# A change to a kernel

A Trainium2 kernel in raw Bass. Each change is traced through the code before it is run; then its result is given, and at the end why.

## The inputs

The reference program's inputs, by name, type and shape:

~~~text
x: float32 [12500, 128]
src: int32 [212500]
dst: int32 [212500]
edge_type_8: int32 [212500]
L0_gnn_w1: float32 [8, 128, 128]
L0_gnn_sl1: float32 [128, 128]
L0_gnn_b1: float32 [128]
L0_gnn_w2: float32 [8, 128, 128]
L0_gnn_sl2: float32 [128, 128]
L0_gnn_b2: float32 [128]
L1_gnn_W1: float32 [128, 128]
L1_gnn_b1: float32 [128]
L1_gnn_W2: float32 [128, 128]
L1_gnn_b2: float32 [128]
~~~

## The kernel

This version passes the check below. Parts that the changes do not touch are left out, as marked.

~~~python
import concourse.bass as bass
from concourse import mybir
from contextlib import ExitStack
F32 = mybir.dt.float32
I32 = mybir.dt.int32
BF16 = mybir.dt.bfloat16
U8 = mybir.dt.uint8
ALU = mybir.AluOpType
ACT = mybir.ActivationFunctionType
AX = mybir.AxisListType
P = 128
D = 128
# ... lines 13 to 16 left out
KG = 7
# ... lines 18 to 20 left out
RING = 8
PAIR = 2
PR = RING // PAIR
PT = PAIR * KG
# ... lines 25 to 29 left out
NG = NT // KG
IT = NG // RING
# ... lines 32 to 36 left out
    def of(self, h):
        return self.tiles[h - self.at * PAIR]
FULL = Part(0, [KG] * RING)
LEFT = Part(0, [min(KG, TILES - g * KG) for g in range(IT * RING, NG)])
LEFT_PARTS = [Part(0, LEFT.tiles[:PAIR]), Part(1, LEFT.tiles[PAIR:])]
ENDS = len(LEFT.pairs)
NGP = NG // PAIR
OFFS = 16
assert NT % KG == 0 and min(LEFT.tiles) > 0 and NG % PAIR == 0 and RING % PAIR == 0 and PR % BUFS == 0
assert LEFT.groups % PAIR == 0 and BUFS < ENDS < PR and PAIR == BUFS and PT <= OFFS
CH = 512
CB = CH // P
NCH = -(-N // CH)
LASTN = N - (NCH - 1) * CH
LASTB = -(-LASTN // P)
NB = (NCH - 1) * CB + LASTB
NPAD = NB * P
assert LASTB == 2
ACC = NPAD + GN
NODE_BITS = 5
NODES = 1 << NODE_BITS
COLS = GN // NODES + 1
SPOTS = COLS * NODES
DEG_COLS = NPAD // NODES
assert CH % NODES == 0 and NPAD % NODES == 0
DEG_PARTS = 4
DEG_ROWS = DEG_COLS // DEG_PARTS
assert DEG_COLS % DEG_PARTS == 0 and DEG_ROWS <= P
OWN = (UN - 2, UN - 1)
# ... lines 66 to 73 stand in the diff
HEAD = (NCH - 1) * CH
EARLY = [0, PT, PT + KG]
TURN = PR - 1
assert LEFT_PARTS[1].at + len(LEFT_PARTS[1].pairs) == TURN and max(EARLY) <= PT + KG
class Chain:
    def __init__(self, eng, sem, base):
        self.eng, self.sem, self.base, self.n = eng, sem, base, 0
    def then(self, ins):
        ins.then_inc(self.sem, 1)
        self.n += 1
        self.eng.wait_ge(self.sem, self.base + self.n)
def gate(eng, passed):
    eng.sem_inc(passed, 1)
def bc_last(ap, n):
    return ap.unsqueeze(len(ap.shape)).broadcast_to([*ap.shape, n])
def build(nc, x, src, dst, rel, w1, sl1, b1, w2, sl2, b2, gw1, gb1, gw2, gb2, out):
    with ExitStack() as top:
        def sb(name, shape, dt=F32):
            return top.enter_context(nc.sbuf_tensor(name, shape, dt))
        def scratch(name, *shape):
            return nc.dram_tensor(name, shape, F32, kind="Internal").ap()
        x1_d, part_d, h_d = (scratch(n, NPAD, D) for n in ("x1_d", "part_d", "h_d"))
        dinv_d = scratch("dinv_d", NPAD)
        own_d = nc.dram_tensor("own_d", (IT + 1, len(OWN), P), I32, kind="Internal").ap()
        c = Shared()
        c.W = [sb("w1s", [P, NREL, D]), sb("w2s", [P, NREL, D])]
        c.SL = [sb("sl1s", [P, D]), sb("sl2s", [P, D])]
        c.B = [sb("b1s", [P, 1]), sb("b2s", [P, 1])]
        c.GW = [sb("gw1s", [P, D]), sb("gw2s", [P, D])]
        c.GB = [sb("gb1s", [P, 1]), sb("gb2s", [P, D])]
# ... lines 104 to 110 left out
        c.idx = sb("idx", [P, UN], I32)
# ... lines 112 to 117 left out
        c.off_i = sb("off_i", [1, NGP, OFFS], I32)
# ... lines 119 to 125 left out
        c.acc = sb("acc", [P, ACC])
# ... lines 127 to 133 left out
        loads = [(c.W[0], w1.rearrange("r i o -> i r o")), (c.W[1], w2.rearrange("r i o -> i r o")),
                 (c.SL[0], sl1), (c.SL[1], sl2), (c.GW[0], gw1), (c.GW[1], gw2),
                 (c.B[0], b1.rearrange("(p a) -> p a", a=1)), (c.B[1], b2.rearrange("(p a) -> p a", a=1)),
                 (c.GB[0], gb1.rearrange("(p a) -> p a", a=1)), (c.GB[1], gb2.partition_broadcast(P))]
# ... lines 138 to 177 left out
class Shared:
    pass
# ... lines 180 to 182 left out
class Blocks:
    def __init__(self, nc, ctx):
        def sb(name, shape, dt=F32):
            return ctx.enter_context(nc.sbuf_tensor(f"b_{name}", shape, dt))
        self.spot = sb("spot", [P, NT])
        self.gs_low, self.gs_block, self.gb_i = sb("gs_low", [P, NG], I32), sb("gs_block", [P, NG]), sb("gb_i", [1, NG], I32)
class Early:
    BATCH = CB
    def __init__(self, nc, top, c):
# ... lines 192 to 194 left out
        self.idx, self.src, self.kept = sb("idx", [P, max(EARLY)], I32), sb("src", [P, max(EARLY)]), sb("kept", [P, max(EARLY)])
# ... lines 196 to 199 left out
        self.hots = [c.acc[:, b * w:(b + 1) * w].rearrange("p (a e) -> p a e", a=LASTB) for b in range(2)]
        self.chunk = c.acc[:, 2 * w:2 * w + LASTB * D].rearrange("p (a f) -> p a f", a=LASTB)
# ... lines 202 to 207 left out
    def of(self, g):
        tiles = range(EARLY[g.turns])
        return [tiles[t:t + self.BATCH] for t in tiles[::self.BATCH]], sum(-(-n // self.BATCH) for n in EARLY[:g.turns])
# ... lines 211 to 213 left out
    def pe(self, pe, g):
        batches, before = self.of(g)
# ... lines 216 to 224 left out
        pe.wait_ge(self.chunk_in, 16 * g.turns)
# ... lines 226 to 237 left out
    def dve(self, dve, g):
        batches, before = self.of(g)
# ... lines 240 to 250 left out
        for b, tiles in enumerate(batches):
            dve.wait_ge(self.found, before + b + 1)
            for j, t in enumerate(tiles):
# ... lines 254 to 256 left out
                ins = dve.scalar_tensor_tensor(row, row, self.kept[:, t:t + 1], self.found_ps[b % 2][:, j * P:(j + 1) * P],
                                               ALU.mult, ALU.add)
# ... lines 259 to 261 left out
    def zero(self, act, g, zeroed):
        batches, before = self.of(g)
        zero(act, self.c, self.c.acc[:, self.used:]).then_inc(zeroed, 1)
        act.wait_ge(self.fixed, before + len(batches))
        zero(act, self.c, self.c.acc[:, 0:self.used]).then_inc(zeroed, 1)
class Prologue:
    def __init__(self, nc, ctx, c, early, blocks, edges, loads):
        def sb(name, shape, dt=F32):
            return ctx.enter_context(nc.sbuf_tensor(f"p_{name}", shape, dt))
        def sem(name):
            return c.top.enter_context(nc.semaphore(f"p_{name}"))
        self.nc, self.c, self.early, self.blocks, self.edges, self.loads = nc, c, early, blocks, edges, loads
        w = NTB * P
        part = [c.acc[0:TB, i * w:(i + 1) * w] for i in range(6)]
# ... lines 276 to 278 left out
        assert 6 * w <= ACC and UN * P <= E
# ... lines 280 to 287 left out
        (self.padded, self.consts, self.ident, self.weights_in, self.early_in, self.early_turned, self.dve_cast,
         self.act_cast, self.tiles, self.turned, self.node_src_out, self.lo_hi_rel_out, self.steps, self.zeroed,
         self.ready, self.iota_in, self.own_moved) = (
            sem(n) for n in ("padded", "consts", "ident", "weights_in", "early_in", "early_turned", "dve_cast",
                             "act_cast", "tiles", "turned", "node_src_out", "lo_hi_rel_out", "steps", "zeroed",
                             "ready", "iota_in", "own_moved"))
        self.raw_in = [sem(f"raw_in{n}") for n in range(3)]
# ... lines 295 to 300 left out
        before = (NTB - 1) * TB
# ... lines 302 to 316 left out
        for to, of in self.loads:
# ... lines 318 to 339 left out
    def pe(self, pe, idx_ready):
# ... lines 341 to 362 left out
        pe.wait_ge(idx_ready, PR)
# ... lines 364 to 386 left out
    def act(self, act):
# ... lines 388 to 390 left out
        for m in range(self.BANKS):
            act.wait_ge(self.turned, m + 1)
            self.place(act.copy, c.node, 0, m).then_inc(self.node_src_out, 1)
        act.wait_ge(self.raw_in[self.REL], 48)
        act.copy(self.rawf[self.REL], self.raw[self.REL]).then_inc(self.act_cast, 1)
        act.wait_ge(self.raw_in[self.SRC], 48)
        act.copy(self.rawf[self.SRC], self.raw[self.SRC]).then_inc(self.act_cast, 1)
        for m in range(self.BANKS):
            act.wait_ge(self.turned, 4 * self.BANKS + m + 1)
            self.place(act.copy, c.src_i, 0, m).then_inc(self.node_src_out, 1)
# ... lines 401 to 403 left out
        zero(act, c, c.acc[:, :]).then_inc(self.zeroed, 1)
        act.wait_ge(self.own_moved, 48)
        act.wait_ge(self.ready, 1)
    def dve(self, dve, t, g):
# ... lines 408 to 413 left out
        dve.tensor_copy(c.idx[:, :], c.psum[self.EARLY_BANK][:, 0:UN]).then_inc(g.idx_ready, PR)
# ... lines 415 to 422 left out
        ch = Chain(dve, self.steps, 0)
# ... lines 424 to 431 left out
        for m in range(self.BANKS):
            dve.wait_ge(self.turned, 2 * self.BANKS + m + 1)
            bank, n = self.bank(m, 0)
            assert n * TB % KG == 0
# ... lines 436 to 445 left out
        node_blocks(dve, c, ch, c.glo, self.blocks)
# ... lines 447 to 451 left out
        ch.then(dve.scalar_tensor_tensor(c.key[:, :], t[1][:, :], float(NREL), c.relf[:, :], ALU.mult, ALU.add))
# ... lines 453 to 467 left out
        ch.then(dve.tensor_scalar(sp[:, 3:4], sp[:, 2:3], 1.0, None, ALU.add))
# ... lines 469 to 471 left out
        ch.then(dve.tensor_scalar(sp[:, 5:6], sp[:, 3:4], float(GN // TN), -1.0, ALU.mult, ALU.add))
        ch.then(dve.tensor_tensor(sp[:, 5:6], sp[:, 5:6], sp[:, 4:5], ALU.mult))
        ch.then(dve.tensor_scalar(sp[:, 2:3], sp[:, 5:6], 1.0, None, ALU.add))
# ... lines 475 to 480 left out
        ch.then(dve.tensor_scalar(c.rounds_i[:, :], sp[0:1, 2:4], sp[0:1, 6:7], None, ALU.add))
# ... lines 482 to 485 left out
        dve.sem_inc(self.ready, 1)
def by_group(a):
    return a[:, :].rearrange("p (g k) -> p g k", k=KG)
def zero(act, c, ap):
    return act.copy(ap, c.zeros_bf[0:ap.shape[0], 0:1].broadcast_to([*ap.shape]))
def window_columns(dve, c, ch, gs, start, t2):
    gsb = bc_last(gs[:, :], KG)
    ch.then(dve.scalar_tensor_tensor(by_group(t2), gsb, float(GN - TN), by_group(start), ALU.add, ALU.min))
    ch.then(dve.tensor_scalar(c.gs8[:, :], gs[0:1, :], float(NREL), None, ALU.mult))
    by_pair = lambda ap: ap.rearrange("o (p j) -> o p j", j=PAIR)
    ch.then(dve.scalar_tensor_tensor(
        c.off_i[:, :, 0:PT].rearrange("o p (j k) -> o p j k", k=KG),
# ... lines 498 to 508 left out
def windows(dve, c, ch, t, blocks):
    t1, t2 = t
    n = ch.n
    ch.then(dve.tensor_scalar(c.gs[:, :], c.glo[:, :], c.step_g[:, 0:1], None, ALU.add))
    if blocks:
        spot = blocks.spot
        node_blocks(dve, c, ch, c.gs, blocks)
# ... lines 516 to 518 left out
        ch.then(dve.scalar_tensor_tensor(spot[:, :], spot[:, :], 1.0, t2[:, :], ALU.add, ALU.mult))
        ch.then(dve.tensor_scalar(c.carry[:, :], c.step_t[:, :], FAR, -1.0, ALU.mult, ALU.add))
        ch.then(dve.tensor_scalar(spot[:, :], spot[:, :], c.carry[:, 0:1], None, ALU.add))
    ch.then(dve.tensor_tensor(by_group(t1), by_group(c.lo_b), bc_last(c.gs[:, :], KG), ALU.max))
    ch.then(dve.tensor_scalar(t1[:, :], t1[:, :], c.step_t[:, 0:1], None, ALU.add))
    window_columns(dve, c, ch, c.gs, t1, t2)
    ch.then(dve.tensor_tensor(t1[:, :], c.node[:, :], t1[:, :], ALU.is_ge))
    ch.then(dve.scalar_tensor_tensor(t2[:, :], t2[:, :], float(NREL), c.relf[:, :], ALU.mult, ALU.add))
    ch.then(dve.scalar_tensor_tensor(t2[:, :], t2[:, :], 1.0, t1[:, :], ALU.add, ALU.mult))
    ch.then(dve.tensor_scalar(c.key[:, :], t2[:, :], -1.0, None, ALU.add))
    ch.then(dve.tensor_scalar(c.step_t[:, :], c.step_t[:, :], float(TN), None, ALU.add))
    ch.then(dve.tensor_scalar(c.carry[:, :], c.step_t[:, :], float(GN), float(GN), ALU.is_ge, ALU.mult))
    ch.then(dve.tensor_tensor(c.step_t[:, :], c.step_t[:, :], c.carry[:, :], ALU.subtract))
    ch.then(dve.tensor_tensor(c.step_g[:, :], c.step_g[:, :], c.carry[:, :], ALU.add))
    assert ch.n - n == window_steps(blocks)
def window_steps(blocks):
    return 28 if blocks else 16
FAR = 1048576.0
class Chunk:
    def __init__(self, q, k, m, s=0, b=CB):
# ... lines 539 to 541 left out
        self.free = m + 1 - s
        self.cols = bass.ds(k * CH, self.n)
        self.blocks = bass.ds(k * CB, b)
# ... lines 545 to 574 left out
class Gathers:
    def __init__(self, nc, top, c, tag, table, which, turns, incs, then):
        def sem(name):
            return top.enter_context(nc.semaphore(f"{tag}_{name}"))
        self.c, self.table, self.which, self.incs = c, table, which, incs
        self.most = N // GN + 2 if which else 4 * (N // GN + 1) + 1
        self.turns, self.then = turns, then
        self.landed = [sem(f"landed{h}") for h in range(RING + PAIR)]
        assert [s.num - self.landed[0].num for s in self.landed] == list(range(RING + PAIR))
        self.own = [[sem(f"own{o}_{b}") for b in range(OWN_SEMS)] for o in range(len(OWN))]
        assert [s.num - self.landed[-1].num for own in self.own for s in own] == list(range(1, len(OWN) * OWN_SEMS + 1))
        self.list_in = [sem(f"list_in{o}") for o in range(len(OWN))]
        self.cleared = sem("cleared")
        self.idx_ready = sem("idx_ready")
        self.summed = sem("summed")
    def place(self, s):
        p, t = divmod(s, PT)
        return (p + self.turns * TURN) % PR * PT + t
    def start(self, pe):
        pe.sem_inc(self.summed, self.incs * PR)
    def pairs_summed(self, q, i, p):
        return q * (self.incs * NGP) + (i * (self.incs * PR) + self.incs * (p + 1))
    def cols(self, p):
        return self.c.idx[:, p * PT:(p + 1) * PT]
    def hand_over(self, act, rounds):
        act.wait_ge(self.idx_ready, rounds * ((IT + 1) * PR) + PR)
        act.sem_inc(self.then.idx_ready, PR)
    def begin(self, eng):
        if self.turns:
            eng.wait_ge(self.c.over, self.turns)
            gate(eng, self.c.passed)
    def take(self, act, p, q, i):
        act.wait_ge(self.idx_ready, (q * (IT + 1) + i - 1) * PR + p + 1)
# ... lines 608 to 613 stand in the diff
        then, tiles = self.then, EARLY[self.then.turns]
        last, free = TURN, IT
        if tiles > PT:
            last, free = 0, IT + 1
        pool.wait_ge(self.summed, rounds * (self.incs * NGP) + self.incs * (free * PR + last + 1 - NGP))
        pool.wait_ge(stored, rounds * NCH)
        gate(pool, self.c.passed)
        for t in range(tiles):
            pool.indirect_dma_start(
                out=self.c.rows[:, then.place(t), :], out_offset=None, in_=then.table[0:HEAD, :],
                in_offset=bass.IndirectOffsetOnAxis(ap=self.c.early.idx[:, t:t + 1], axis=0)
            ).then_inc(then.landed[t // KG], 16)
    def run(self, pool, ready, stored):
        def iteration(q, i, part, skip=0, first=False):
            for p in part.pairs:
                if (p + 1) * PT <= skip:
                    continue
                pool.wait_ge(self.idx_ready, (q * (IT + 1) + i) * PR + p + 1)
                gate(pool, self.c.passed)
                for h in range(p * PAIR, (p + 1) * PAIR):
                    for k in range(part.of(h)):
                        s, slot = h * KG + k, h if k < halves(part, h) else RING + h % PAIR
                        if s < skip or (part is FULL and s in (OWN[:BY_ACT] if first else OWN)):
                            continue
                        pool.indirect_dma_start(
                            out=self.c.rows[:, self.place(s), :], out_offset=None, in_=self.table[:, :],
                            in_offset=bass.IndirectOffsetOnAxis(ap=self.c.idx[:, s:s + 1], axis=0)
                        ).then_inc(self.landed[slot], 16)
        def one_round(q, skip=0):
# ... lines 643 to 647 left out
        pool.sem_inc(self.cleared, 1)
        for own in self.own[BY_ACT]:
            pool.sem_inc(own, 1)
        one_round(0, EARLY[self.turns])
# ... lines 652 to 655 left out
        with pool.If(rounds > 1):
            with pool.Fori(1, rounds) as q:
                pool.wait_ge(self.summed, q * (self.incs * NGP) + self.incs * PR)
# ... lines 659 to 661 left out
                pool.sem_clear(range(self.landed[0].num, self.own[-1][-1].num + 1))
                pool.sem_inc(self.cleared, 1)
                for own in self.own[BY_ACT]:
                    pool.sem_inc(own, 1)
                one_round(q)
        pool.end_ifs()
        if self.then is not None:
            self.early(pool, rounds, stored)
    def fetch_list(self, eng, o, i):
        eng.dma_start(self.c.list_i[o][0:1, :], self.c.own_d[bass.ds(i, 1), o, :]).then_inc(self.list_in[o], 16)
    def own_free(self, eng, o, q, i):
        eng.wait_ge(self.summed, self.pairs_summed(q, i, OWN[o] // PT))
# ... lines 674 to 677 left out
    def load_own(self, nc, eng, o, lists):
        c = self.c
        to, table = c.rows[:, self.place(OWN[o]), :].bitcast(U8), self.table.bitcast(U8).rearrange("n b -> (n b)")
        for first in [n * LIST for n in lists]:
            _, starts = nc.values_load_multi_w_load_instructions(
                c.list_i[o][0:1, first:first + LIST], engines=bass.OrderedEngineSet([eng.engine]),
                min_val=0, max_val=(N - 1) * ROW, skip_runtime_bounds_check_because="nodes of the graph")
            for row, start in enumerate(starts, first):
                eng.dma_start(to[row:row + 1, :], table[bass.ds(start, ROW)].unsqueeze(0)
                              ).then_inc(self.own[o][row // (P // OWN_SEMS)], 16)
    def wait_rows(self, pe, part, h, i, k):
        tiles, half = part.of(h), halves(part, h)
        assert OWN == (UN - 2, UN - 1)
        if part is FULL and h == RING - 1:
# ... lines 692 to 696 left out
            if by == BY_SYNC:
                for own in self.own[by]:
                    pe.wait_ge(own, i * rows + rows)
            elif by == BY_ACT:
                for own in self.own[by]:
                    pe.wait_ge(own, i * rows + 1)
# ... lines 703 to 706 left out
def relational_sum(nc, ctx, c, tag, g, W, tail, prologue, early):
    def sb(name, shape, dt=F32):
        return ctx.enter_context(nc.sbuf_tensor(f"{tag}_{name}", shape, dt))
    def sem(name):
        return c.top.enter_context(nc.semaphore(f"{tag}_{name}"))
    most, summed = g.most, g.summed
    S = sb("S", [P, BUFS, PT, TK])
# ... lines 714 to 717 left out
    hot = sb("hot", [P, BUFS, PT, SPOTS], BF16) if counts else None
    placed = sb("placed", [P, BUFS, PAIR, SPOTS], BF16) if counts else None
    hot_ready = sem("hot_ready")
    agg_out = sem("agg_out")
    mixed = sem("mixed")
    added = sem("added")
    counted = sem("counted")
    tallied = sem("tallied")
    steps, table_steps = sem("steps"), sem("table_steps")
    zeroed, zeros = prologue.zeroed if prologue else sem("zeroed"), 2
    agg_ps, mix_ps, cnt_ps = c.psum[0:2], c.psum[2], c.psum[5][0:NODES, 0:PAIR * COLS]
    NIT = IT + ENDS
    blocks = prologue and prologue.blocks
    def sync(sync):
# ... lines 732 to 738 left out
        sync.sem_inc(c.over, 1)
    def scalar(act):
# ... lines 741 to 747 left out
        with act.Fori(0, rounds) as q:
# ... lines 749 to 751 left out
            by_chunk(act, c, q, iteration, tail.act_early, tail.act_late)
            g.list_there(act, BY_ACT, q, IT)
# ... lines 754 to 756 left out
    def gpsimd(pool):
        if prologue:
            prologue.pool(pool)
        g.run(pool, prologue and prologue.ready, tail.stored)
    def tensor(pe):
        g.begin(pe)
        g.start(pe)
        pe.sem_inc(mixed, 1)
# ... lines 765 to 770 left out
        with pe.Fori(0, rounds) as q:
            pe.wait_ge(hot_ready, q * NGP + 1)
            pe.wait_ge(g.cleared, q + 1)
            gate(pe, c.passed)
            def iteration(i, part):
                n = pe.snap(q * NG + i * RING)
                np = pe.snap(q * NGP + i * PR)
# ... lines 778 to 784 left out
                for p in part.pairs:
                    pb = p % BUFS
                    _, offs = nc.values_load_multi_w_load_instructions(
                        c.off_i[0:1, bass.ds(i * PR + p, 1), :], engines=bass.OrderedEngineSet([pe.engine]),
                        min_val=0, max_val=(GN - TN) * NREL, skip_runtime_bounds_check_because="clamped on the chip")
                    for j in range(PAIR):
# ... lines 791 to 811 left out
                        mm.then_inc(summed, 1)
# ... lines 813 to 817 left out
    def vector(dve):
        g.begin(dve)
        dve.sem_inc(added, 1)
        dve.sem_inc(agg_out, BUFS)
        dve.sem_inc(tallied, 1)
# ... lines 823 to 834 left out
        def one_hot(p, q, i, ch):
            b = p % BUFS
            at = bass.ds(i * UN + p * PT, PT)
            dve.wait_ge(summed, g.pairs_summed(q, i, p - BUFS + PR))
            if counts:
                ch.then(dve.tensor_tensor(hot[:, b, :, :], spots.unsqueeze(1).broadcast_to([P, PT, SPOTS]),
                                          bc_last(blocks.spot[:, at], SPOTS), ALU.is_equal))
                with nc.allow_low_precision("counts of at most KG"):
                    dve.tensor_reduce(placed[:, b, :, :], hot[:, b, :, :].rearrange("p (j k) n -> p j n k", k=KG), AX.X,
                                      ALU.add)
            dve.tensor_tensor(S[:, b, :, :], c.iota[:, :].unsqueeze(1).broadcast_to([P, PT, TK]),
# ... lines 846 to 848 left out
        def ahead(part, p):
            return part is FULL or p + BUFS < ENDS
        def part_steps(part):
            adds = part.groups - 1 if part is FULL else len(part.pairs) * (PAIR - 1)
            return (len(part.pairs) + sum(ahead(part, p) for p in part.pairs) if counts else 0) + adds
        left_steps = [part_steps(part) for part in LEFT_PARTS]
        round_steps = first_steps + IT * part_steps(FULL) + sum(left_steps)
        with dve.Fori(0, rounds) as q:
            with dve.If(rounds > 1):
                windows(dve, c, Chain(dve, table_steps, q * window_steps(blocks) + 2), t, blocks)
                gate(dve, c.passed)
            dve.end_ifs()
            ch = Chain(dve, steps, q * round_steps)
# ... lines 862 to 865 left out
            def iteration(i, part):
                np = dve.snap(q * NGP + i * PR)
                before = left_steps[0] if part is LEFT_PARTS[1] else 0
                ch = Chain(dve, steps, q * round_steps + (i * part_steps(FULL) + (first_steps + before)))
# ... lines 870 to 875 left out
                def add(at, starts):
                    dve.wait_ge(mixed, q * NIT + i + (at + 2))
                    for j, start in enumerate(starts):
                        window = c.acc[:, bass.ds(start, GN)]
                        ins = dve.tensor_tensor(window, window, mix_ps[:, j * GN:(j + 1) * GN], ALU.add)
# ... lines 881 to 883 left out
                    dve.wait_ge(added, q * NIT + i + (at + 2))
                blocks_at = load(blocks.gb_i, DEG_COLS) if counts else None
                starts = load(c.gs_i, NPAD) if part is not FULL else None
                n = dve.snap(q * NG + i * RING)
                dve.wait_ge(mixed, q * NIT + i + 1)
                for p in part.pairs:
                    first = (p - part.at) * PAIR
                    for h in range(p * PAIR, (p + 1) * PAIR):
                        dve.wait_ge(summed, n + (h + 1 + RING))
                        dve.tensor_copy(agg[:, h, :, :], agg_ps[h % BUFS][:, :].rearrange("p (n r) -> p n r", r=NREL)
                                        ).then_inc(agg_out, 1)
                    if counts:
                        dve.wait_ge(counted, np + (p + 1))
                        for j in range(PAIR):
                            window = c.found[:, bass.ds(blocks_at[first + j], COLS)]
                            ins = dve.tensor_tensor(window, window, cnt_ps[:, j * COLS:(j + 1) * COLS], ALU.add)
                            if j < PAIR - 1:
                                ch.then(ins)
                        ins.then_inc(tallied, 1)
                    if ahead(part, p):
                        one_hot((p + BUFS) % PR, q, i + (p + BUFS) // PR, ch)
                    if part is not FULL:
                        add(p, starts[first:first + PAIR])
                if part is FULL:
                    add(0, load(c.gs_i, NPAD))
                gate(dve, c.passed)
                assert ch.n == part_steps(part)
            by_chunk(dve, c, q, iteration, tail.dve_early, tail.dve_late)
# ... lines 912 to 931 stand in the diff
    def sb(name, shape, dt=F32):
        return ctx.enter_context(nc.sbuf_tensor(f"{tag}_{name}", shape, dt))
    def sem(name):
        return c.top.enter_context(nc.semaphore(f"{tag}_{name}"))
    most, summed = g.most, g.summed
    S = sb("S", [P, BUFS, PT, GN])
    hot_ready = sem("hot_ready")
    added = sem("added")
    steps, table_steps, zeroed = sem("steps"), sem("table_steps"), sem("zeroed")
    sum_ps = c.psum[0:2]
    def sync(sync):
        g.begin(sync)
        early.sync(sync, g)
        tail.start_sync(sync)
        rows_and_chunks(nc, sync, c, g, tail, rounds_of(sync, c, 1, most))
    def scalar(act):
        g.begin(act)
        early.zero(act, g, zeroed)
        rounds = rounds_of(act, c, 1, most)
        with act.Fori(0, rounds) as q:
            def iteration(i, part):
                if part is FULL:
                    indices_and_own(nc, act, g, q, i)
            by_chunk(act, c, q, iteration, tail.act_early, tail.act_late)
            g.list_there(act, BY_ACT, q, IT)
            g.again(act, q)
        tail.end_act(act, rounds)
    def gpsimd(pool):
        g.run(pool, None, None)
    def tensor(pe):
# ... lines 962 to 965 left out
        with pe.Fori(0, rounds) as q:
            pe.wait_ge(g.cleared, q + 1)
            gate(pe, c.passed)
            def iteration(i, part):
                np = pe.snap(q * NGP + i * PR)
                for p in part.pairs:
# ... lines 972 to 981 left out
                    mm.then_inc(summed, 1)
            by_chunk(pe, c, q, iteration, tail.pe_early, tail.pe_late)
    def vector(dve):
        g.begin(dve)
        dve.sem_inc(added, BUFS)
# ... lines 987 to 991 left out
        def one_hot(p, q, i):
            dve.wait_ge(summed, g.pairs_summed(q, i, p - BUFS + PR))
            dve.tensor_tensor(
                S[:, p % BUFS, :, :], c.iota[:, 0:GN].unsqueeze(1).broadcast_to([P, PT, GN]),
                bc_last(c.key[:, bass.ds(i * UN + p * PT, PT)], GN), ALU.is_equal).then_inc(hot_ready, 1)
        per_table = 4
        with dve.Fori(0, rounds) as q:
            ch = Chain(dve, table_steps, q * per_table + 1)
            ch.then(dve.tensor_scalar(c.gs[:, :], c.glo[:, :], c.step_g[:, 0:1], None, ALU.add))
            ch.then(dve.tensor_scalar(c.gs_i[:, :], c.gs[0:1, :], float(NPAD), None, ALU.min))
            ch.then(dve.tensor_tensor(by_group(c.key), by_group(c.node), bc_last(c.gs[:, :], KG), ALU.subtract))
            ch.then(dve.tensor_scalar(c.step_g[:, :], c.step_g[:, :], float(GN), None, ALU.add))
            assert ch.n == per_table
# ... lines 1005 to 1008 left out
            def iteration(i, part):
                np = dve.snap(q * NGP + i * PR)
                ch = Chain(dve, steps, np * (PAIR - 1) + part.at * (PAIR - 1))
# ... lines 1012 to 1014 left out
                for p in part.pairs:
                    dve.wait_ge(summed, np + (p + 1 + PR))
                    for j in range(PAIR):
                        window = c.acc[:, bass.ds(starts[(p - part.at) * PAIR + j], GN)]
                        ins = dve.tensor_tensor(window, window, sum_ps[p % BUFS][:, j * GN:(j + 1) * GN], ALU.add)
# ... lines 1020 to 1023 left out
                    if part is FULL or p + BUFS < ENDS:
                        one_hot((p + BUFS) % PR, q, i + (p + BUFS) // PR)
                gate(dve, c.passed)
            by_chunk(dve, c, q, iteration, tail.dve_early, tail.dve_late)
        tail.end_dve(dve)
    return Programs(sync, scalar, gpsimd, tensor, vector)
def rows(table, ch):
    return table[ch.cols, :].rearrange("(p a) f -> p a f", a=ch.b)
def rows_of_all(table, tile, ch):
    if not ch.last:
        return rows(table, ch), tile[:, :, :]
    assert LASTN % LASTB == 0
# ... lines 1036 to 1038 left out
        of, to = rows_of_all(table, to, ch)
# ... lines 1040 to 1042 left out
def rows_in(ch, tables=1):
    return (ch.i + 1) * (16 * tables)
def rows_and_chunks(nc, sync, c, g, tail, rounds):
    with sync.Fori(0, rounds) as q:
        def reach(k):
            def rows_of(i, part):
                g.fetch_list(sync, BY_SYNC, i)
                g.own_free(sync, BY_SYNC, q, i)
                g.load_own(nc, sync, BY_SYNC, range(LISTS))
# ... lines 1052 to 1071 left out
        for ch in two:
            tail.load_late(sync, ch)
        finish(Chunk(q, NCH - 3, q * NCH + (NCH - 3)))
        for ch in two:
            finish(ch)
def blocks(ap):
    return ap.rearrange("p (a f) -> p a f", f=D)
# ... lines 1079 to 1092 left out
class Sets:
# ... lines 1094 to 1101 left out
    def sb(self, name, shape):
        return self.ctx.enter_context(self.nc.sbuf_tensor(f"{self.tag}_{name}", shape, F32))
    def sem(self, name):
        return self.c.top.enter_context(self.nc.semaphore(f"{self.tag}_{name}"))
    def sems(self, name):
        return [self.sem(f"{name}{s}") for s in range(2)]
class Tail1:
    def __init__(self, nc, ctx, c, x, x1_d):
        new = Sets(nc, c, ctx, "d1")
        self.c, self.x, self.x1_d = c, x, x1_d
        self.xr, self.yr = new.by_rows("xr"), new.by_rows("yr")
        self.xT = self.pre = new.by_cols("xT")
        self.x_in = new.sems("x_in")
        (self.x_turned, self.xT_done, self.selfed, self.pre_done, self.y_turned, self.y_done,
         self.out, self.stored, self.zeroed) = (
            new.sem(n) for n in ("x_turned", "xT_done", "selfed", "pre_done", "y_turned", "y_done",
                                 "out", "stored", "zeroed"))
        last = c.psum[7][:, 0:LASTB * P]
        self.PT = self.PS = [c.psum[6], last]
        self.PO = [c.psum[4], last]
    def start_sync(self, sync):
        sync.sem_inc(self.x_turned, 1)
        sync.sem_inc(self.stored, 1)
        sync.wait_ge(self.zeroed, 1)
    def load_early(self, sync, ch):
        sync.wait_ge(self.x_turned, ch.free)
        load_rows(sync, self.xr[ch.s], self.x, ch, self.x_in[ch.s])
    def load_late(self, sync, ch):
        pass
    def store(self, sync, ch):
        sync.wait_ge(self.y_done, ch.m + 2)
        sync.dma_start(rows(self.x1_d, ch), self.yr[ch.s][:, :, :]).then_inc(self.out, 16)
    def settle(self, sync, ch):
        sync.wait_ge(self.out, ch.m * 16 + 16)
        sync.sem_inc(self.stored, 1)
    def pe_early(self, pe, chunks):
        for ch in chunks:
            pe.wait_ge(self.x_in[ch.s], rows_in(ch))
            turn_rows(pe, ch, self.PT[ch.s], self.xr[ch.s], self.c.ident).then_inc(self.x_turned, 1)
        for ch in chunks:
            pe.wait_ge(self.xT_done, ch.m + 1)
            pe.matmul(self.PS[ch.s][:, :], self.c.SL[0][:, :], self.xT[ch.s][:, :], start=True, stop=True
                      ).then_inc(self.selfed, 1)
    def pe_late(self, pe, chunks, ahead):
        for ch in chunks:
            pe.wait_ge(self.pre_done, ch.m + 1)
            pe.wait_ge(self.y_done, ch.free)
# ... lines 1149 to 1178 stand in the diff
    def __init__(self, nc, ctx, c, x, x1_d, part_d, h_d, dinv_d):
        new = Sets(nc, c, ctx, "d2")
        self.c, self.x, self.x1_d, self.part_d, self.h_d, self.dinv_d = c, x, x1_d, part_d, h_d, dinv_d
        self.x1r, self.xr, self.rr, self.zr, self.zb, self.pr, self.hr = (
            new.by_rows(n) for n in ("x1r", "xr", "rr", "zr", "zb", "pr", "hr"))
        self.xT, self.pre, self.zT, self.fT = (new.by_cols(n) for n in ("xT", "pre", "zT", "fT"))
        self.st, self.mv = new.per_row("st", 6), new.per_row("mv", 2)
        self.sd, self.rstd = new.per_row("sd", 1), new.per_row("rstd", 1)
        self.x1_in, self.x_in = new.sems("x1_in"), new.sems("x_in")
        (self.x_turned, self.xT_done, self.selfed, self.pre_done, self.yzf_turned,
         self.res_done, self.var_done, self.sd_done, self.z_done, self.zf_copied, self.fv_mm,
         self.h_done, self.p_done, self.out, self.stored, self.steps, self.zeroed) = (
            new.sem(n) for n in ("x_turned", "xT_done", "selfed", "pre_done", "yzf_turned",
                                 "res_done", "var_done", "sd_done", "z_done", "zf_copied", "fv_mm",
                                 "h_done", "p_done", "out", "stored", "steps", "zeroed"))
        self.degs_turned, self.degs, self.roots, self.dinv_moved = (
            new.sem(n) for n in ("degs_turned", "degs", "roots", "dinv_moved"))
        self.PD = c.psum[7][0:DEG_ROWS, LASTB * P:LASTB * P + DEG_PARTS * NODES]
        last = c.psum[7][:, 0:LASTB * P]
        self.PT = self.PS = [c.psum[6], last]
        self.PO = self.PF = self.PV = [c.psum[4], last]
        self.PZ = self.PH = [c.psum[5], c.psum[5][:, 0:LASTB * P]]
    def start_sync(self, sync):
        sync.sem_inc(self.x_turned, 1)
        sync.sem_inc(self.res_done, 1)
        sync.sem_inc(self.stored, 1)
        sync.wait_ge(self.degs, 2)
        sync.dma_start(self.dinv_d.rearrange("(b c i) -> c b i", b=DEG_PARTS, i=NODES), self.c.deg[:, :, :]
# ... lines 1207 to 1214 left out
    def load_early(self, sync, ch):
        sync.wait_ge(self.x_turned, ch.free)
        load_rows(sync, self.x1r[ch.s], self.x1_d, ch, self.x1_in[ch.s])
    def load_late(self, sync, ch):
        sync.wait_ge(self.res_done, ch.free)
# ... lines 1220 to 1225 left out
    def settle(self, sync, ch):
        sync.wait_ge(self.out, ch.m * 32 + 32)
        sync.sem_inc(self.stored, 1)
    def pe_early(self, pe, chunks):
        c = self.c
        for ch in chunks:
            pe.wait_ge(self.x1_in[ch.s], rows_in(ch))
            turn_rows(pe, ch, self.PT[ch.s], self.x1r[ch.s], c.ident).then_inc(self.x_turned, 1)
        for ch in chunks:
            pe.wait_ge(self.xT_done, ch.m + 1)
            pe.matmul(self.PS[ch.s][:, :], c.SL[1][:, :], self.xT[ch.s][:, :], start=True, stop=True
                      ).then_inc(self.selfed, 1)
    def pe_late(self, pe, chunks, ahead):
        c = self.c
        for ch in chunks:
            pe.wait_ge(self.pre_done, ch.m + 1)
            pe.wait_ge(self.p_done, ch.free)
            turn_nodes(pe, ch, self.PO[ch.s], self.pre[ch.s], c.ident).then_inc(self.yzf_turned, 1)
        self.pe_early(pe, ahead)
        for ch in chunks:
            pe.wait_ge(self.z_done, ch.m + 1)
            turn_within(pe, ch, self.PZ[ch.s], self.zr[ch.s], c.ident).then_inc(self.yzf_turned, 1)
        for ch in chunks:
            pe.wait_ge(self.zf_copied, ch.m * 2 + 1)
            pe.matmul(self.PF[ch.s][:, :], c.GW[0][:, :], self.zT[ch.s][:, :], start=True, stop=True
                      ).then_inc(self.fv_mm, 1)
        for ch in chunks:
            pe.wait_ge(self.zf_copied, ch.m * 2 + 2)
            for a in range(ch.b):
                mm = pe.transpose(self.PH[ch.s][:, a * P:(a + 1) * P], self.fT[ch.s][:, a * P:(a + 1) * P], c.ident[:, :])
            mm.then_inc(self.yzf_turned, 1)
            for a in range(ch.b):
                mm = pe.matmul(self.PV[ch.s][:, a * D:(a + 1) * D], self.fT[ch.s][:, a * P:(a + 1) * P], c.GW[1][:, :],
# ... lines 1259 to 1280 stand in the diff
            mm = pe.transpose(self.PD[:, b * NODES:(b + 1) * NODES], c.found[:, b * DEG_ROWS:(b + 1) * DEG_ROWS],
                              c.ident[0:NODES, 0:NODES])
        mm.then_inc(self.degs_turned, 1)
    def start_act(self, act):
        act.wait_ge(self.degs, 1)
        act.activation(self.c.deg[:, :, :], self.c.deg[:, :, :], ACT.Sqrt).then_inc(self.roots, 1)
    def end_act(self, act, rounds):
        pass
    def start_dve(self, dve):
        dve.sem_inc(self.p_done, 1)
        dve.wait_ge(self.degs_turned, 1)
        dve.tensor_scalar(self.c.deg[:, :, :], self.PD.rearrange("p (b i) -> p b i", i=NODES), 1.0, None, ALU.max
                          ).then_inc(self.degs, 1)
        dve.wait_ge(self.roots, 1)
# ... lines 1295 to 1301 stand in the diff
            dve.wait_ge(self.selfed, ch.m + 1)
            dve.scalar_tensor_tensor(self.pre[ch.s][:, :], self.PS[ch.s][:, :], c.B[1][:, 0:1], c.acc[:, ch.cols],
                                     ALU.add, ALU.add).then_inc(self.pre_done, 1)
        for ch in chunks:
            dve.wait_ge(self.yzf_turned, ch.m * 3 + 1)
# ... lines 1307 to 1312 stand in the diff
            stats(dve, steps, c.passed, self.rr[ch.s], self.st[ch.s], self.mv[ch.s], ch.b)
            dve.sem_inc(self.var_done, 1)
        for ch in chunks:
            dve.wait_ge(self.sd_done, ch.m + 1)
            steps.then(dve.reciprocal(self.rstd[ch.s][:, :, :], self.sd[ch.s][:, :, :]))
            normed(dve, steps, self.rr[ch.s], self.mv[ch.s], self.rstd[ch.s], self.zr[ch.s], ch.b)
            dve.sem_inc(self.z_done, 1)
# ... lines 1320 to 1325 stand in the diff
            dve.wait_ge(self.stored, ch.free)
            dve.tensor_tensor(self.hr[ch.s][:, :, :], blocks(self.PH[ch.s][:, :]), bc_last(c.dinv[:, ch.blocks], D),
                              ALU.mult).then_inc(self.h_done, 1)
        for ch in chunks:
            dve.wait_ge(self.fv_mm, ch.m * 2 + 2)
            dve.tensor_tensor(self.pr[ch.s][:, :, :], blocks(self.PV[ch.s][:, :]), self.zb[ch.s][:, :, :], ALU.add
                              ).then_inc(self.p_done, 1)
        assert steps.n == 5 * len(chunks)
    def end_dve(self, dve):
        pass
class Tail3:
    def __init__(self, nc, ctx, c, part_d, out):
        new = Sets(nc, c, ctx, "d3")
        self.c, self.part_d, self.result = c, part_d, out
        self.pr, self.ag, self.rr, self.o = (new.by_rows(n) for n in ("pr", "ag", "rr", "o"))
        self.aT = new.by_cols("aT")
# ... lines 1342 to 1349 stand in the diff
        sync.sem_inc(self.stored, 1)
    def load_early(self, sync, ch):
        pass
    def load_late(self, sync, ch):
        sync.wait_ge(self.r_done, ch.free)
        load_rows(sync, self.pr[ch.s], self.part_d, ch, self.in_[ch.s])
    def store(self, sync, ch):
        sync.wait_ge(self.o_done, ch.m + 1)
        o = self.o[ch.s]
        to, of = rows_of_all(self.result, o, ch)
        sync.dma_start(to, of).then_inc(self.out, 16)
    def settle(self, sync, ch):
        sync.wait_ge(self.out, ch.m * 16 + 16)
        sync.sem_inc(self.stored, 1)
    def pe_early(self, pe, chunks):
        pass
    def pe_late(self, pe, chunks, ahead):
        c = self.c
        for ch in chunks:
            pe.wait_ge(self.aT_done, ch.m + 1)
            pe.wait_ge(self.r_done, ch.free)
            for a in range(ch.b):
                mm = pe.matmul(self.PV[ch.s][:, a * D:(a + 1) * D], self.aT[ch.s][:, every(ch, a)], c.GW[1][:, :],
                               start=True, stop=True)
            mm.then_inc(self.v_mm, 1)
    def act_early(self, act, chunks):
# ... lines 1376 to 1384 stand in the diff
    def end_act(self, act, rounds):
        pass
    def start_dve(self, dve):
        pass
    def dve_early(self, dve, chunks):
# ... lines 1390 to 1396 stand in the diff
            steps.then(dve.tensor_tensor(self.ag[ch.s][:, :, :], blocks(self.PV[ch.s][:, :]),
                                         bc_last(c.dinv[:, ch.blocks], D), ALU.mult))
            dve.wait_ge(self.in_[ch.s], rows_in(ch))
            dve.tensor_tensor(self.rr[ch.s][:, :, :], self.pr[ch.s][:, :, :], self.ag[ch.s][:, :, :], ALU.subtract
                              ).then_inc(self.r_done, 1)
        for ch in chunks:
            dve.wait_ge(self.r_done, ch.m + 2)
            stats(dve, steps, c.passed, self.rr[ch.s], self.st[ch.s], self.mv[ch.s], ch.b)
            dve.sem_inc(self.var_done, 1)
        for ch in chunks:
            dve.wait_ge(self.sd_done, ch.m + 1)
            steps.then(dve.reciprocal(self.rstd[ch.s][:, :, :], self.sd[ch.s][:, :, :]))
            dve.wait_ge(self.stored, ch.free)
            normed(dve, steps, self.rr[ch.s], self.mv[ch.s], self.rstd[ch.s], self.o[ch.s], ch.b)
            dve.sem_inc(self.o_done, 1)
        assert steps.n == 5 * len(chunks)
    def end_dve(self, dve):
        pass
def stats(dve, steps, passed, r, st, mv, b):
    for a in range(b):
        ins = dve.bn_stats(st[:, a, :], r[:, a, :])
    steps.then(ins)
    gate(dve, passed)
    for a in range(b):
        ins = dve.bn_aggr(mv[:, a, :], st[:, a, :])
    steps.then(ins)
def normed(dve, steps, r, mv, rstd, z, b):
    for a in range(b):
        ins = dve.tensor_scalar(z[:, a, :], r[:, a, :], mv[:, a, 0:1], rstd[:, a, :], ALU.subtract, ALU.mult)
    steps.then(ins)
# ... lines 1427 to 1443 left out
~~~

## The check

Each version is built for the chip and then run in the instruction-level simulator with its race detector on. The run must end, and the outputs must be finite and agree with the reference within bounds. A version can fail by a data race, a semaphore race, a deadlock, NaN or inf, wrong values, a read of memory that it has not written, or a refusal by the build. The simulator fills memory that was never written with NaN and refuses most reads of bytes that still belong to an earlier tile.

## Change 1, to the kernel above

~~~diff
--- before.py
+++ after.py
@@ -66,8 +66,7 @@
 BY_SYNC, BY_ACT = range(2)
 LIST = 16
 LISTS = P // LIST
-AT_ONCE = 3
-assert LISTS == AT_ONCE + 1 + 4
+AT_ONCE = (3, 3, 1)
 OWN_SEMS = 2
 ROW = 4 * D
 IOTA_BANK = 3
@@ -608,6 +607,7 @@
         act.wait_ge(self.summed, self.pairs_summed(q, i, p))
         act.copy(self.cols(p), self.c.src_i[:, bass.ds(i * UN + p * PT, PT)]).then_inc(self.idx_ready, 1)
     def again(self, act, q):
+        act.wait_ge(self.summed, q * (self.incs * NGP) + self.incs * (NGP + PR))
         for p in range(PR):
             self.take(act, p, q + 1, 0)
     def early(self, pool, rounds, stored):
@@ -912,20 +912,22 @@
         tail.end_dve(dve)
     return Programs(sync, scalar, gpsimd, tensor, vector)
 def indices_and_own(nc, act, g, q, i):
+    at_once = AT_ONCE[g.turns]
+    own = range(at_once, LISTS)
     with act.If(i > 0):
-        g.load_own(nc, act, BY_ACT, [AT_ONCE])
+        g.load_own(nc, act, BY_ACT, own[:-4])
     act.end_ifs()
     for p in range(PR):
         g.take(act, p, q, i + 1)
         if p < PR // 2:
             with act.If(i > 0):
-                g.load_own(nc, act, BY_ACT, [AT_ONCE + 1 + 2 * p, AT_ONCE + 2 + 2 * p])
+                g.load_own(nc, act, BY_ACT, own[-4:][2 * p:2 * p + 2])
             act.end_ifs()
         if p == PR // 2:
             g.fetch_list(act, BY_ACT, i + 1)
     with act.If(i < IT - 1):
         g.own_free(act, BY_ACT, q, i + 1)
-        g.load_own(nc, act, BY_ACT, range(AT_ONCE))
+        g.load_own(nc, act, BY_ACT, range(at_once))
     act.end_ifs()
 def plain_sum(nc, ctx, c, g, tail, early):
     tag = "r3"
@@ -1149,30 +1151,33 @@
             turn_nodes(pe, ch, self.PO[ch.s], self.pre[ch.s], self.c.ident).then_inc(self.y_turned, 1)
         self.pe_early(pe, ahead)
     def act_early(self, act, chunks):
-        for ch in chunks:
-            act.wait_ge(self.x_turned, ch.m + 2)
-            act.copy(self.xT[ch.s][:, :], self.PT[ch.s][:, :]).then_inc(self.xT_done, 1)
+        pass
     def act_late(self, act, chunks, ahead):
-        for ch in chunks:
-            act.wait_ge(self.y_turned, ch.m + 1)
-            act.wait_ge(self.stored, ch.free)
-            act.activation(self.yr[ch.s][:, :, :], blocks(self.PO[ch.s][:, :]), ACT.Relu).then_inc(self.y_done, 1)
-        self.act_early(act, ahead)
+        pass
     def start_act(self, act):
-        act.sem_inc(self.y_done, 1)
+        pass
     def start_pe(self, pe):
         pass
     def end_act(self, act, rounds):
         pass
     def start_dve(self, dve):
+        dve.sem_inc(self.y_done, 1)
         dve.memset(self.xr[1][:, :, :], 0.0).then_inc(self.zeroed, 1)
     def dve_early(self, dve, chunks):
-        pass
+        for ch in chunks:
+            dve.wait_ge(self.x_turned, ch.m + 2)
+            dve.tensor_copy(self.xT[ch.s][:, :], self.PT[ch.s][:, :]).then_inc(self.xT_done, 1)
     def dve_late(self, dve, chunks, ahead):
         for ch in chunks:
             dve.wait_ge(self.selfed, ch.m + 1)
             dve.scalar_tensor_tensor(self.pre[ch.s][:, :], self.PS[ch.s][:, :], self.c.B[0][:, 0:1],
                                      self.c.acc[:, ch.cols], ALU.add, ALU.add).then_inc(self.pre_done, 1)
+        for ch in chunks:
+            dve.wait_ge(self.y_turned, ch.m + 1)
+            dve.wait_ge(self.stored, ch.free)
+            dve.tensor_scalar(self.yr[ch.s][:, :, :], blocks(self.PO[ch.s][:, :]), 0.0, None, ALU.max
+                              ).then_inc(self.y_done, 1)
+        self.dve_early(dve, ahead)
     def end_dve(self, dve):
         pass
 class Tail2:
@@ -1259,22 +1264,12 @@
                                start=True, stop=True)
             mm.then_inc(self.fv_mm, 1)
     def act_early(self, act, chunks):
-        for ch in chunks:
-            act.wait_ge(self.x_turned, ch.m + 2)
-            act.copy(self.xT[ch.s][:, :], self.PT[ch.s][:, :]).then_inc(self.xT_done, 1)
+        pass
     def act_late(self, act, chunks, ahead):
-        self.act_early(act, ahead)
         for ch in chunks:
             act.wait_ge(self.var_done, ch.m + 1)
             act.activation(self.sd[ch.s][:, :, :], self.mv[ch.s][:, :, 1:2], ACT.Sqrt, bias=self.c.eps[:, 0:1]
                            ).then_inc(self.sd_done, 1)
-        for ch in chunks:
-            act.wait_ge(self.yzf_turned, ch.m * 3 + 2)
-            act.copy(self.zT[ch.s][:, :], self.PZ[ch.s][:, :]).then_inc(self.zf_copied, 1)
-        for ch in chunks:
-            act.wait_ge(self.fv_mm, ch.m * 2 + 1)
-            act.activation(self.fT[ch.s][:, :], self.PF[ch.s][:, :], ACT.Relu, bias=self.c.GB[0][:, 0:1]
-                           ).then_inc(self.zf_copied, 1)
     def start_pe(self, pe):
         c = self.c
         for b in range(DEG_PARTS):
@@ -1295,7 +1290,9 @@
         dve.reciprocal(self.c.deg[:, :, :], self.c.deg[:, :, :]).then_inc(self.degs, 1)
         dve.memset(self.xr[1][:, :, :], 0.0).then_inc(self.zeroed, 1)
     def dve_early(self, dve, chunks):
-        pass
+        for ch in chunks:
+            dve.wait_ge(self.x_turned, ch.m + 2)
+            dve.tensor_copy(self.xT[ch.s][:, :], self.PT[ch.s][:, :]).then_inc(self.xT_done, 1)
     def dve_late(self, dve, chunks, ahead):
         c = self.c
         for ch in chunks:
@@ -1307,6 +1304,7 @@
             dve.wait_ge(self.x_in[ch.s], rows_in(ch))
             dve.scalar_tensor_tensor(self.rr[ch.s][:, :, :], blocks(self.PO[ch.s][:, :]), 0.0, self.xr[ch.s][:, :, :],
                                      ALU.max, ALU.add).then_inc(self.res_done, 1)
+        self.dve_early(dve, ahead)
         steps = Chain(dve, self.steps, chunks[0].m * 5)
         for ch in chunks:
             dve.wait_ge(self.res_done, ch.m + 2)
@@ -1320,6 +1318,13 @@
         for ch in chunks:
             steps.then(dve.tensor_tensor(self.zb[ch.s][:, :, :], self.zr[ch.s][:, :, :],
                                          c.GB[1][:, :].unsqueeze(1).broadcast_to([P, ch.b, D]), ALU.add))
+        for ch in chunks:
+            dve.wait_ge(self.yzf_turned, ch.m * 3 + 2)
+            dve.tensor_copy(self.zT[ch.s][:, :], self.PZ[ch.s][:, :]).then_inc(self.zf_copied, 1)
+        for ch in chunks:
+            dve.wait_ge(self.fv_mm, ch.m * 2 + 1)
+            dve.tensor_scalar(self.fT[ch.s][:, :], self.PF[ch.s][:, :], c.GB[0][:, 0:1], 0.0, ALU.add, ALU.max
+                              ).then_inc(self.zf_copied, 1)
         for ch in chunks:
             dve.wait_ge(self.yzf_turned, ch.m * 3 + 3)
             dve.wait_ge(self.dinv_moved, 48)
@@ -1342,8 +1347,8 @@
         self.st, self.mv = new.per_row("st", 6), new.per_row("mv", 2)
         self.sd, self.rstd = new.per_row("sd", 1), new.per_row("rstd", 1)
         self.in_ = new.sems("in")
-        (self.whole, self.aT_done, self.v_mm, self.r_done, self.var_done, self.sd_done, self.o_done, self.out, self.stored, self.steps) = (
-            new.sem(n) for n in ("whole", "aT_done", "v_mm", "r_done", "var_done", "sd_done", "o_done", "out", "stored", "steps"))
+        (self.aT_done, self.v_mm, self.r_done, self.var_done, self.sd_done, self.o_done, self.out, self.stored, self.steps) = (
+            new.sem(n) for n in ("aT_done", "v_mm", "r_done", "var_done", "sd_done", "o_done", "out", "stored", "steps"))
         self.PV = [c.psum[4], c.psum[6][:, 0:LASTB * P]]
     def start_sync(self, sync):
         sync.sem_inc(self.r_done, 1)
@@ -1376,9 +1381,6 @@
         pass
     def act_late(self, act, chunks, ahead):
         for ch in chunks:
-            act.wait_ge(self.whole, ch.m + 1)
-            act.copy(self.aT[ch.s][:, :], self.c.acc[:, ch.cols]).then_inc(self.aT_done, 1)
-        for ch in chunks:
             act.wait_ge(self.var_done, ch.m + 1)
             act.activation(self.sd[ch.s][:, :, :], self.mv[ch.s][:, :, 1:2], ACT.Sqrt, bias=self.c.eps[:, 0:1]
                            ).then_inc(self.sd_done, 1)
@@ -1390,7 +1392,8 @@
         pass
     def dve_late(self, dve, chunks, ahead):
         c = self.c
-        dve.sem_inc(self.whole, len(chunks))
+        for ch in chunks:
+            dve.tensor_copy(self.aT[ch.s][:, :], c.acc[:, ch.cols]).then_inc(self.aT_done, 1)
         steps = Chain(dve, self.steps, chunks[0].m * 5)
         for ch in chunks:
             dve.wait_ge(self.v_mm, ch.m + 1)
~~~

### Trace

1. Inventory, in diff order.
- `AT_ONCE` becomes the tuple `(3, 3, 1)`, and its assert goes.
- `again` gains one wait on `summed`.
- `indices_and_own` splits its lists by `g.turns`.
- Tail1: the `xT` copy (from `PT`) and the Relu into `yr` (from `PO`) move from ScalarE to VectorE. The seed of `y_done` moves with them.
- Tail2: the `xT`, `zT` and `fT` evacuations move to VectorE, and `dve_early(ahead)` stands before the statistics.
- Tail3: the copy of `c.acc` into `aT` moves to VectorE, and `whole` is removed.
- No buffer grows.

2. List split. `P = 128` and `LIST = 16` give `LISTS = 8`. `RING = 8` and `PAIR = 2` give `PR = 4`.
- `at_once = 3`: `own` is 3..7, `own[:-4]` is [3], p=0 takes [4,5], p=1 takes [6,7]. The preload is 0..2. This matches the old code exactly.
- `at_once = 1`: preload [0], then [1,2,3], [4,5], [6,7]. All eight lists occur once.
- Does `fetch_list(act, BY_ACT, i + 1)` at p=2 overwrite a list still to be read? The last load for i is at p=1, so the order is unchanged. Each `own` semaphore still gets 64 rows times 16 per trip.
- `g.turns` also indexes the three-entry `EARLY`, so the tuple index is in range. Hidden uses of `AT_ONCE` cannot be checked.

3. The new wait in `again`. `start` seeds `summed` with `incs*PR`, and a round adds `incs*NGP`. After round q the value is `(q+1)*incs*NGP + incs*PR`. The wait asks for `q*incs*NGP + incs*(NGP+PR)`, the same number, so it is reachable and exact.
Is it needed? `take(p, q+1, 0)` asks for `(q+1)*incs*NGP + incs*(p+1)`, which means `NGP-PR+p+1` pairs of round q. With `NGP = IT*PR + ENDS` and `ENDS < PR`, that is less than the `IT*PR+p+1` which pair p of the leftover part needs. Without ScalarE tail waits, ScalarE could overwrite `c.idx` under a leftover gather. The new wait closes this, since a summed pair had its rows landed.
Can it deadlock? It stands after `by_chunk` and `list_there`, so ScalarE has already given every `sd_done` of the round. The leftover indices were taken in trip IT-1. TensorE can finish the round without more from ScalarE.

4. ScalarE running ahead in Tail1. `take(p,q,i+1)` waits for pair (i,p) to be summed. `own_free(act, BY_ACT, q, i+1)` waits for pair (i,3). Neither relied on the tail. Could an own-row DMA of the next round precede `sem_clear`? In round q the first own load follows pair 3 of trip 0, and TensorE reaches that only after `pe.wait_ge(g.cleared, q + 1)`. The race closes there.
The later stage zeroes `c.acc` only after `g.begin`, which waits for `c.over`. The `begin` line closes that access too.

5. Tail1 on VectorE. `xT` and `pre` are one buffer. Trip m: write `pre`, `pre_done`; TensorE turns `pre` into `PO`; VectorE waits `y_turned >= m+1`, writes `yr`, then copies `PT` of m+1 into the same buffer. The wait on `y_turned` proves TensorE has read `pre`. The first trip has only the early copy, gated by `x_turned >= m+2` over a seed of 1. A new round's first copy waits `x_turned`, and TensorE issues that after every earlier `turn_nodes`.
`PT` and `PS` share a bank: TensorE writes the ahead turn after `pre_done`, by which time VectorE has read `PS`. It writes `PS` after `xT_done`. `y_done` has the seed 1 and one increment per chunk, now all from VectorE, so the store's `m+2` and TensorE's `ch.free` mean what they did.

6. Does Tail1 form a new cycle? VectorE waits `y_turned` (TensorE needs `pre_done`, given earlier, and `y_done >= free`, given in the preceding trip), `stored >= free` (the store of m-1 needs `y_done` of m-1), then `x_turned` of ahead. TensorE gives the last after `x_in`, and the load waits only for `x_turned` of earlier chunks. The order within sync is left out. Tail2 already made VectorE wait in `dve_late` for `yzf_turned` 3m+2, which TensorE gives only after `pe_early(ahead)`, under the same `by_chunk`. The dependency shape is thus already used, and no printed edge returns to VectorE.

7. Tail2 counts. Are the `chunks` lists of one element? `yzf_turned` 3m+1 for the second of two would be unreachable, because TensorE gives only two increments before waiting `z_done`. So late lists are single; `ahead` may hold two, and both `xT_done` waits count in order.
VectorE order in trip m: `pre`, residual, ahead `xT`, statistics, normalisation, `zb`, wait 3m+2, `zT`, wait `fv_mm` 2m+1, `fT`, wait 3m+3, `hr`, `pr`. TensorE order: turn nodes, ahead turn, ahead matmul, `PZ`, `PF`, `PH`, `PV`. They interlock: `PZ` needs `z_done` (before `zT`); `PF` needs `zf_copied` 2m+1 (after `zT`); `PH` and `PV` need 2m+2 (after `fT`).
`PF` overwrites `PO` after the residual read, as `z_done` follows it. `PH` overwrites `PZ` after `zT`. `PV` overwrites `PF` after `fT`. The last chunk shares psum[5] with chunk m-1, but its `PZ` waits `z_done`, and VectorE issues that work after reading the earlier `PH` and waiting on `fv_mm`. Does that wait prove the `PH` read finished? The statistics chain waits later VectorE instructions, and the Trainium skill page on PSUM states that VectorE's queue is strict FIFO. The close holds.

8. WAR on `zT` and `fT`. The old matmuls reading them finished before `fv_mm` 2m+2, on which VectorE waited in the previous trip. `xT` ahead is written while TensorE may hold the previous `xT` matmul: `selfed` for m was waited at the head of `dve_late`. Closed for the one-slot case; slot 1 has its own tile.

9. Operand legality. `tensor_scalar(fT, PF, GB[0][:, 0:1], 0.0, add, max)` has one PSUM tensor, one pointer scalar and one immediate, fp32 out: relu(x+b). `tensor_scalar(..., 0.0, None, ALU.max)` and the copies have one PSUM input. The Trainium skill's "PSUM — Partial Sum Buffer" page limits VectorE to one PSUM tensor input, which is kept. The shapes match those ScalarE used.

10. Tail3. `tensor_copy(aT, acc)` follows the adds on the same engine. The Trainium skill's "VectorE: DVE Perf Modes" page warns that its drain does not cover a read after a write. Is there a wait on the last `added`? The lines after the add are left out. The old code gave `whole` by a bare `dve.sem_inc` at this same spot and ScalarE read `acc` on it; a bare `dve.sem_inc` by itself proves no completion of the adds, so a preceding wait on the add or an explicit drain is what that read rested on. Adds with overlapping runtime windows need that wait or drain as well. The reuse of `aT` is covered by the previous `v_mm` wait, and `aT_done` still counts one per chunk. `whole` has no remaining printed user.

11. Weighing. No printed line fails. The riskiest new access is the `aT` copy of `c.acc`, which rests on a wait or an explicit drain in omitted lines that the old handoff also needed. Next is the reuse of `xT`/`pre` in Tail1, closed by `dve.wait_ge(self.y_turned, ch.m + 1)`. ScalarE's freedom to overwrite `c.idx` is closed by the new wait in `again`. The forecast is a pass, with residual doubt on the unseen schedule of `by_chunk` and sync.

Verdict before the run: it passes the check (chance of passing: 83 in 100).

### Result

The version passed the check. It also gave the right result on a Trainium2 chip.

## Why change 1 passed

A near version failed with a data race:

~~~text
RaceCondition: Single-core race (core 0)
WRITE(idx) without proper synchronization with prior op READ(idx) that updates r1_landed0 to 3264, but this WRITE only waited on r1_landed0 >= 3248.
Prior Instruction I-11240 :  PL DMACopy out=[dt.float32@rows_set:[[7168, 128], [1, 128]]] in=[dt.float32@in_x_dram_set:[[128, 12500], [1, 128]], dt.int32@idx_set:[[56, 128], [1, 1]], R[Pool_last_index_11238]] queue=qPoolDynamic mode=Copy oob_is_err=True cce_op=AluOpType.bypass single_packet=False ant_dge_precooked=False  update:S[r1_landed0]+=16
[cut]
~~~

From that version to this one:

~~~diff
--- before.py
+++ after.py
@@ -608,4 +608,5 @@
         act.copy(self.cols(p), self.c.src_i[:, bass.ds(i * UN + p * PT, PT)]).then_inc(self.idx_ready, 1)
     def again(self, act, q):
+        act.wait_ge(self.summed, q * (self.incs * NGP) + self.incs * (NGP + PR))
         for p in range(PR):
             self.take(act, p, q + 1, 0)
~~~

The change removes every ScalarE wait of Tail1, among them `act.wait_ge(self.y_turned, ch.m + 1)`. That wait likely used to hold ScalarE until the leftover pairs were summed. Now ScalarE can reach `again` early and overwrite `c.idx` while Pool gathers still read their offsets from it.

The wait in `take` does not cover this. For p = 0 it asks `summed` for `(q+1)*incs*NGP + incs`. With the seed `incs*PR` removed, that proves NGP - PR + 1 pairs of round q. The assert `BUFS < ENDS < PR` with PR = 4 and BUFS = 2 gives ENDS = 3, so NGP = IT*PR + 3 and the proof covers exactly IT*PR pairs: every full pair and no leftover pair.

The near version lacks only the added wait, and its message fits. If `halves`, which is not printed, leaves all seven gathers of a full group on the group's own slot, a full trip adds 7 × 16 = 112 to `r1_landed0`, and 3248 = 29 × 112. The read that brings it to 3264 is one gather more, likely the first of leftover group 0; the overwrite is likely `take` for p = 0.

The new line `act.wait_ge(self.summed, q * (self.incs * NGP) + self.incs * (NGP + PR))` proves all NGP pairs, whose rows must have landed. The deciding rule is in the code's counts and the message: offsets may be overwritten only after the gather reading them has completed.

The trace in hindsight. The forecast was right. Step 3 decided it: its count NGP-PR+p+1 is IT*PR+p, one short of the IT*PR+p+1 needed, as the message shows.

Step 6 is false where it says Tail2 "already made VectorE wait in `dve_late` for `yzf_turned` 3m+2". The old VectorE waited for 3m+1 and 3m+3; 3m+2 was ScalarE's wait. The 3m+3 increment also follows `pe_early(ahead)`, so the argument survives.

Step 10 rested on left-out lines after the add, and step 6 on the left-out order in sync and `by_chunk`. The pass settles both for the simulated run.

To carry over. When waits are moved off an engine that also refills gather offsets, recount, seed included, what its remaining wait proves about the last partial batch before the refill for the next round.
